# A change to a kernel

A Trainium2 kernel in raw Bass. Each change is traced through the code before it is run; then its result is given, and at the end why.

## The inputs

From the reference program:

~~~python
kernel_name = 'mk_macaron_d2_jaxref_r4_067d3d'
~~~

The reference program's inputs, by name, type and shape:

~~~text
L0_attn_x: float32 [2, 2048, 256]
L0_attn_Wq: float32 [256, 256]
L0_attn_bq: float32 [256]
L0_attn_Wk: float32 [256, 256]
L0_attn_bk: float32 [256]
L0_attn_Wv: float32 [256, 256]
L0_attn_bv: float32 [256]
L0_attn_Wo: float32 [256, 256]
L0_attn_bo: float32 [256]
L0_ffn_gate_weight: float32 [64, 256]
L0_ffn_e_bias: float32 [64]
L0_ffn_w1: float32 [64, 128, 256]
L0_ffn_w2: float32 [64, 256, 128]
L0_ffn_w3: float32 [64, 128, 256]
L0_ffn_shared_gate: float32 [256, 256]
L0_ffn_shared_up: float32 [256, 256]
L0_ffn_shared_down: float32 [256, 256]
L1_attn_Wq1: float32 [256, 256]
L1_attn_Wq2: float32 [256, 256]
L1_attn_Wk1: float32 [256, 256]
L1_attn_Wk2: float32 [256, 256]
L1_attn_Wv: float32 [256, 512]
L1_attn_Wc: float32 [512, 256]
L1_attn_lq1: float32 [16, 16]
L1_attn_lk1: float32 [16, 16]
L1_attn_lq2: float32 [16, 16]
L1_attn_lk2: float32 [16, 16]
L1_ffn_gate_w: float32 [256, 32]
L1_ffn_shared_gate_w: float32 [256, 512]
L1_ffn_shared_up_w: float32 [256, 512]
L1_ffn_shared_down_w: float32 [512, 256]
L1_ffn_routed_gate_w: float32 [32, 256, 512]
L1_ffn_routed_up_w: float32 [32, 256, 512]
L1_ffn_routed_down_w: float32 [32, 512, 256]
~~~

## The kernel

This version passes the check below. Parts that the changes do not touch are left out, as marked.

~~~python
import math
from contextlib import ExitStack
import numpy as np
import concourse.bass as bass
import concourse.mybir as mybir
from concourse.alu_op_type import AluOpType as ALU
ACT = mybir.ActivationFunctionType
AX = mybir.AxisListType
F32 = mybir.dt.float32
F16 = mybir.dt.float16
BF16 = mybir.dt.bfloat16
I32 = mybir.dt.int32
P = 128
B, S, H = 2, 2048, 256
T = B * S
NT = T // P
BLK = 512
NB = T // BLK
TPB = BLK // P
HC = H // P
EPS = 1e-5
NEG_BIG = -3.0e38
ds = bass.ds
E0, K0, NG0, TG0, CAP, F0 = 64, 8, 8, 4, 256, 128
PER_G = E0 // NG0
S0 = CAP // P
E1, F1 = 32, 512
NS1 = T // P + E1
ROW0 = H + E0
ROW1 = H + 1
DUMMY = T
# ... lines 32 to 42 stand in the diff
    def step(self, ins):
        ins.then_inc(self.sem, 1)
        self.n = self.n + 1
    def wait(self):
        self.eng.wait_ge(self.sem, self.n)
    def link(self, ins):
        self.step(ins)
        self.wait()
class Scope:
    retired = []
    def __init__(self, nc, name):
        self.nc, self.name, self.stack, self.sems = nc, name, ExitStack(), []
    def __enter__(self):
        self.stack.__enter__()
        return self
    def __exit__(self, *a):
        if self.sems:
            for s in Scope.retired:
                self.nc.release_semaphore(s)
            Scope.retired = self.sems
            nums = sorted(s.num for s in self.sems)
            first = nums[0]
            for n, after in zip(nums, nums[1:] + [None]):
                if after != n + 1:
                    self.nc.gpsimd.sem_clear(range(first, n + 1))
                    first = after
        return self.stack.__exit__(*a)
    def sb(self, name, shape, dt=F32):
        return self.stack.enter_context(self.nc.sbuf_tensor(f"{self.name}_{name}", shape, dt))
    def ps(self, name, shape, dt=F32):
        return self.stack.enter_context(self.nc.psum_tensor(f"{self.name}_{name}", shape, dt))
    def sem(self, name):
        self.sems.append(self.nc.alloc_semaphore(f"{self.name}_{name}"))
        return self.sems[-1]
def norm_phase(nc, name, x, xnT, ident, rows=None, width=0, gate=None, E=0, logits=None):
    with Scope(nc, name) as sc:
        stats = sc.sb("stats", [P, NT * 6])
        mean = sc.sb("mean", [P, NT])
        var = sc.sb("var", [P, NT])
        tmp = sc.sb("tmp", [P, NT])
        rstd = sc.sb("rstd", [P, NT])
        xn = sc.sb("xn", [P, 2, TPB * H])
        zero = sc.sb("zero", [P, 512])
        psT = sc.ps("psT", [P, 2, HC, BLK])
        s_stat, s_c, s_var, s_std = sc.sem("stat"), sc.sem("chain"), sc.sem("var"), sc.sem("std")
        s_xn, s_tr, s_xnT = sc.sem("xn"), sc.sem("transposed"), sc.sem("xnT")
        s_rows = [sc.sem(f"rows{u}") for u in range(2)]
        s_zero, s_zrow = sc.sem("zero"), sc.sem("zero_rows")
        if gate is not None:
# ... lines 92 to 98 stand in the diff
            @block.sync
            def _(sp):
                if gate is not None:
                    sp.dma_start(gate_sb[:], gate).then_inc(s_gate, 16)
                if rows is not None:
                    sp.wait_ge(s_zero, 1)
                    sp.dma_start(rows[DUMMY:DUMMY + P, :], zero[:, 0:width]).then_inc(s_zrow, 16)
                    with sp.Fori(0, NB // 2) as i:
                        for u in range(2):
                            sp.wait_ge(s_xn, 2 * i + u + 1)
                            sp.dma_start(
                                rows[ds(i * 2 * BLK + u * BLK, BLK), 0:H].rearrange("(j p) h -> p j h", p=P),
                                xn[:, u, :].rearrange("p (j h) -> p j h", h=H)).then_inc(s_rows[u], 16)
                    for u in range(2):
                        sp.wait_ge(s_rows[u], 16 * (NB // 2))
                    sp.wait_ge(s_zrow, 16)
                if gate is not None:
                    sp.wait_ge(s_gate, 16)
            @block.vector
            def _(dve):
                nc.vector.memset(zero[:], 0.0).then_inc(s_zero, 1)
                with dve.Fori(0, NT // 4) as i:
                    for j in range(4):
                        last = nc.vector.bn_stats(stats[:, ds((i * 4 + j) * 6, 6)], x[:, ds((i * 4 + j) * H, H)])
                    last.then_inc(s_stat, 1)
                dve.wait_ge(s_stat, NT // 4)
                c = Chain(dve, s_c)
                c.step(nc.vector.tensor_tensor(mean[:], st[:, :, 1], st[:, :, 4], ALU.add))
                c.step(nc.vector.tensor_tensor(tmp[:], st[:, :, 1], st[:, :, 4], ALU.subtract))
                c.link(nc.vector.tensor_tensor(var[:], st[:, :, 2], st[:, :, 5], ALU.add))
                c.step(nc.vector.tensor_scalar(mean[:], mean[:], 0.5, None, ALU.mult))
                c.link(nc.vector.scalar_tensor_tensor(rstd[:], tmp[:], 0.25, tmp[:], ALU.mult, ALU.mult))
                c.link(nc.vector.scalar_tensor_tensor(tmp[:], var[:], 1.0 / H, rstd[:], ALU.mult, ALU.add))
                nc.vector.tensor_scalar(var[:], tmp[:], EPS, None, ALU.add).then_inc(s_var, 1)
                dve.wait_ge(s_std, 1)
                c.link(nc.vector.reciprocal(rstd[:], tmp[:]))
# ... lines 135 to 203 stand in the diff
        for j in range(TPB):
            for m in range(2):
# ... lines 206 to 242 stand in the diff
    R["psU"] = sc.ps("psU", [P, 2, BLK])
    R["psD"] = sc.ps("psD", [P, TPB, H])
    R["sg"] = sc.sb("sg", [P, 2, 2, BLK])
    R["su"] = sc.sb("su", [P, 2, 2, BLK])
    R["h"] = sc.sb("h", [P, 2, 2, BLK])
    R["sd"] = sc.sb("sd", [P, 2, TPB, H])
    for n in ("g", "u", "silu", "uc", "h", "d", "dc", "add"):
        R["s_" + n] = sc.sem("sh_" + n)
    return R
def positions(nc, dve, c, sel, ce, pos, running, psP, psC, s_pos, s_posread, E, sel_total=None):
    per = BLK // E
    c.link(nc.vector.memset(ce[:, 0:E], 0.0))
    for r in range(NT // per):
        dve.wait_ge(s_pos, r + 1)
        for j in range(per):
            t = r * per + j
            c.link(nc.vector.tensor_tensor(ce[:, (t + 1) * E:(t + 2) * E], ce[:, t * E:(t + 1) * E],
                                           psC[:, j * E:(j + 1) * E], ALU.add))
        nc.vector.tensor_tensor(pos[:, r * BLK:(r + 1) * BLK], ce[:, r * BLK:(r + 1) * BLK], psP[:],
                                ALU.add).then_inc(s_posread, 1)
    dve.wait_ge(s_posread, NT // per)
def positions_pe(nc, pe, selh, tri, ones, psP, psC, s_sel, s_pos, s_posread, E):
    pe.wait_ge(s_sel, 1)
    for r in range(NT * E // BLK):
# ... lines 267 to 271 left out
def invert_dve(nc, dve, R, K, NCOL):
    with dve.Fori(0, NT // TU) as i:
        dve.wait_ge(R["s_oh_used"], i * TU)
        for tt in range(TU):
            for k in range(K):
                r, j = tt * K + k, (i * TU + tt) * K + k
                nc.vector.tensor_scalar(R["ohp"][:, r, :], R["iota"][:, 0:P], R["pf"][:, ds(j, 1)], None,
                                        ALU.is_equal)
                last = nc.vector.tensor_scalar(R["ohc"][:, r, 0:NCOL], R["iota"][:, 0:NCOL],
                                               R["cf"][:, ds(j, 1)], R["code"][:, ds(i * TU + tt, 1)],
                                               ALU.is_equal, ALU.mult)
            last.then_inc(R["s_oh"], 1)
def invert_pe(nc, pe, R, K, NCOL):
    def tile(t, tt, first=False, final=False):
        pe.wait_ge(R["s_oh"], t + 1)
        for k in range(K):
            r = tt * K + k
            mm = nc.tensor.matmul(R["psI"][:, 0:NCOL], R["ohp"][:, r, :], R["ohc"][:, r, 0:NCOL],
                                  start=(first and k == 0), stop=(final and k == K - 1), skip_group_check=True)
        mm.then_inc(R["s_oh_used"], 1)
    for tt in range(TU):
        tile(tt, tt, first=(tt == 0))
    with pe.Fori(1, NT // TU - 1) as i:
# ... lines 295 to 298 left out
def slot_table(nc, dve, c, R, t1, t2, idx, NCOL):
# ... lines 300 to 303 left out
    c.link(nc.vector.scalar_tensor_tensor(t1, raw, float(T // 2), t1, ALU.add, ALU.subtract))
    c.link(nc.vector.scalar_tensor_tensor(t1, t1, R["dummy"][:, 0:1], t2, ALU.subtract, ALU.mult))
    c.link(nc.vector.tensor_scalar(idx, t1, R["dummy"][:, 0:1], None, ALU.add))
# ... lines 307 to 312 left out
def route0_phase(nc, name, D, C, x, xnT, logits, rows, acc, idx):
    N = NT * E0
    with Scope(nc, name) as sc:
        wg, wu, wd = (sc.sb(n, [P, HC, H]) for n in ("wg", "wu", "wd"))
        R = shared_res(sc, 1, x, xnT, wg, wu, wd)
# ... lines 318 to 325 left out
        s_w, s_sc, s_c, s_sel, s_pos, s_pr, s_wn, s_z, s_zd, s_wr, s_acc = (
            sc.sem(n) for n in ("w", "sc", "chain", "sel", "pos", "posread", "wn", "z", "zd", "wr", "acc"))
        ce = scv[:]
        R.update(psI=psP, ohp=sc.sb("ohp", [P, TU * K0, P], F16), ohc=sc.sb("ohc", [P, TU * K0, P], F16),
                 iota=C["iota_h"], code=C["code"], dummy=C["dummy"], pf=sc.sb("pf", [P, NT * K0]),
                 cf=sc.sb("cf", [P, NT * K0]), s_oh=sc.sem("oh"), s_oh_used=sc.sem("oh_used"))
        si = sc.sb("si", [P, NT * K0], I32)
        sa, sb_ = sc.sb("sa", [P, NT * K0], I32), sc.sb("sb", [P, NT * K0], I32)
        with nc.Block() as block:
            @block.sync
            def _(sp):
# ... lines 337 to 348 left out
                sp.wait_ge(R["s_add"], NB)
# ... lines 350 to 358 left out
            def _(act):
                nc.scalar.activation(scv[:], logits[:], ACT.Sigmoid).then_inc(s_sc, 1)
# ... lines 361 to 369 left out
            def _(dve):
# ... lines 371 to 376 left out
                c.link(v.tensor_tensor(te(sfc[:]), te(scv[:]), bias[:].unsqueeze(1).broadcast_to((P, NT, E0)), ALU.add))
# ... lines 378 to 393 left out
                c.link(v.tensor_tensor(gs[:], src[:, 0:n], src[:, n:2 * n], ALU.add))
# ... lines 395 to 400 left out
                c.link(v.tensor_tensor(pair(w2), pair(w2), low, ALU.mult))
                c.link(v.tensor_tensor(w1[:], w1[:], w2[:], ALU.add))
                c.link(v.tensor_reduce(te(gm[:], NG0), pair(w1), AX.X, ALU.add))
                c.link(v.tensor_scalar(gm[:], gm[:], TG0 - 0.5, None, ALU.is_lt))
                c.link(v.tensor_tensor(w1[:].rearrange("p (g k) -> p g k", k=PER_G), q,
                                       gm[:].unsqueeze(2).broadcast_to((P, NT * NG0, PER_G)), ALU.mult))
# ... lines 407 to 415 left out
                c.link(v.tensor_tensor(w1[:], scv[:], sel[:], ALU.mult))
                c.link(v.tensor_reduce(rs[:], te(w1[:]), AX.X, ALU.add))
                c.link(v.tensor_scalar(rs[:], rs[:], 1e-20, None, ALU.add))
                c.link(v.reciprocal(rs[:], rs[:]))
                c.link(v.tensor_scalar(rs[:], rs[:], 0.5 * 2.5, None, ALU.mult))
                v.tensor_tensor(te(wn[:]), te(w1[:]), rs[:].unsqueeze(2).broadcast_to((P, NT, E0)),
                                ALU.mult).then_inc(s_wn, 1)
                positions(nc, dve, c, sel, cebuf(scv, w2), pos, None, psP, psC, s_pos, s_pr, E0)
                c.step(v.scalar_tensor_tensor(w1[:], pos[:], float(CAP), sel[:], ALU.is_lt, ALU.mult))
                c.link(v.tensor_tensor(te(pos[:]), te(pos[:]), C["ecol1"][:].unsqueeze(1).broadcast_to((P, NT, E0)), ALU.add))
                c.link(v.tensor_tensor(pos[:], pos[:], w1[:], ALU.mult))
                for t in range(NT):
                    last = v.max(m8[:, t * 8:t * 8 + 8], pos[:, t * E0:(t + 1) * E0])
                c.link(last)
                c.link(v.tensor_scalar(m8[:], m8[:], -1.0, None, ALU.add))
                split_slots(nc, c, m8[:], si[:], (sa[:], sb_[:]), R["pf"][:], R["cf"][:])
                invert_dve(nc, dve, R, K0, P)
                slot_table(nc, dve, c, R, w1[:, 0:P], w2[:, 0:P], idx[:], P)
def cebuf(a, b):
    return _Two(a, b)
class _Two:
    def __init__(self, a, b):
        self.a, self.b = a, b
    def __getitem__(self, k):
# ... lines 440 to 459 stand in the diff
    with Scope(nc, name) as sc:
        w = sc.sb("w", [P, RING, WF])
        ix = sc.sb("ix", [P, RING, S0], I32)
        g = sc.sb("g", [P, RING, S0, ROW0])
        xe = sc.sb("xe", [P, 2, HC, CAP])
        sg = sc.sb("sg", [P, 2, CAP])
        h = sc.sb("h", [P, 2, CAP])
        y = sc.sb("y", [P, RING, S0, H])
        x2 = sc.sb("x2", [P, NT * H])
        psX = sc.ps("psX", [P, 2, HC, CAP])
        psH = sc.ps("psH", [P, 2, 2, CAP])
        psY = sc.ps("psY", [P, 2, S0, H])
        s_w = [sc.sem(f"w{u}") for u in range(RING)]
        s_ix, s_xt, s_xe, s_h, s_sg, s_hh, s_y, s_yw, s_l = (
            sc.sem(n) for n in ("ix", "xt", "xe", "h", "sg", "hh", "y", "yw", "l"))
        with nc.Block() as block:
            @block.sync
            def _(sp):
                def load(n, u, k, first, last):
                    after(sp, s_y, n, RING, first)
                    sp.dma_start(w[:, u, :], D["L0_w"][ds(n, 1)].rearrange("e p f -> p (e f)")).then_inc(s_w[u], 16)
                rings_of(sp, E0, load)
                for a in range(S0):
                    sp.wait_ge(s_s[a], s0 + 16 * E0)
# ... lines 484 to 487 left out
            def _(pool):
                LEAD = RING - 1
                bound = pool.to_reg(T + P - 1)
                def gather(n, u):
                    nc.gpsimd.tensor_copy(ix[:, u, :], idx[:, ds(n * S0, S0)]).then_inc(s_ix, 1)
                    wait_apart(pool, s_ix, n + 1)
                    for a in range(S0):
                        nc.gpsimd.indirect_dma_start(
                            out=g[:, u, a, :], out_offset=None, in_=rows,
                            in_offset=bass.IndirectOffsetOnAxis(ap=ix[:, u, a:a + 1], axis=0),
                            bounds_check=bound, oob_is_err=True).then_inc(s_g[u], 16)
                def expert(n, u, k, first, last):
                    wait_apart(pool, s_yw, n + 1)
                    for a in range(S0):
                        if first is None or first or run:
                            wait_apart(pool, s_s[a], s0 + n * 16)
                        nc.gpsimd.indirect_dma_start(
                            out=acc[a], out_offset=bass.IndirectOffsetOnAxis(ap=ix[:, u, a:a + 1], axis=0),
                            in_=y[:, u, a, :], in_offset=None,
                            bounds_check=bound, oob_is_err=True, compute_op=ALU.add).then_inc(s_s[a], 16)
                    if last is None or last > LEAD:
                        gather(n + LEAD, (u + LEAD) % RING)
                for u in range(LEAD):
                    gather(u, u)
                rings_of(pool, E0, expert)
            @block.tensor
            def _(pe):
                def transposes(n, u, k, first):
                    pe.wait_ge(s_g[u], g0 + 16 * S0 * k)
                    after(pe, s_xe, n, 2, first)
                    for a in range(S0):
                        for c in range(HC):
                            last = nc.tensor.transpose(psX[:, u % 2, c, a * P:(a + 1) * P],
                                                       g[:, u, a, c * P:(c + 1) * P], ident[:])
                    last.then_inc(s_xt, 1)
                def down(n, u, first):
                    pe.wait_ge(s_hh, n + 1)
                    after(pe, s_yw, n, 2, first)
                    for a in range(S0):
                        last = nc.tensor.matmul(psY[:, u % 2, a, :], h[:, u % 2, a * P:(a + 1) * P],
                                                w[:, u, 2 * HC * F0:], start=True, stop=True)
                    last.then_inc(s_y, 1)
                def expert(n, u, k, first, last):
# ... lines 531 to 535 left out
                    for m in range(2):
                        for c in range(HC):
                            lhs = w[:, u, (m * HC + c) * F0:(m * HC + c + 1) * F0]
                            mm = nc.tensor.matmul(psH[:, u % 2, m, :], lhs, xe[:, u % 2, c, :],
                                                  start=(c == 0), stop=(c == HC - 1))
                    mm.then_inc(s_h, 1)
# ... lines 542 to 547 left out
            def _(act):
                def copy_rows(n, u, first):
                    act.wait_ge(s_xt, n + 1)
                    after(act, s_h, n, 2, first)
                    nc.scalar.copy(xe[:, u % 2], psX[:, u % 2]).then_inc(s_xe, 1)
                def expert(n, u, k, first, last):
                    if last != 1:
                        copy_rows(n + 1, (u + 1) % RING, moved(first, 1))
                    act.wait_ge(s_h, n + 1)
                    after(act, s_hh, n, 2, first)
                    nc.scalar.activation(sg[:, u % 2, :], psH[:, u % 2, 0, :], ACT.Silu).then_inc(s_sg, 1)
# ... lines 559 to 561 left out
            def _(dve):
# ... lines 563 to 569 left out
                def expert(n, u, k, first, last):
                    dve.wait_ge(s_sg, n + 1)
                    after(dve, s_y, n, 2, first)
                    nc.vector.tensor_tensor(h[:, u % 2, :], sg[:, u % 2, :], psH[:, u % 2, 1, :],
                                            ALU.mult).then_inc(s_hh, 1)
# ... lines 575 to 580 left out
def route1_phase(nc, name, D, C, x, xnT, logits, rows, eid, idx, dest):
    N = NT * E1
    with Scope(nc, name) as sc:
        wg, wu = (sc.sb(n, [P, HC, F1]) for n in ("wg", "wu"))
        wd = sc.sb("wd", [P, F1 // P, H])
        R = shared_res(sc, 2, x, xnT, wg, wu, wd)
# ... lines 587 to 594 left out
        s_w, s_top, s_score, s_c, s_sel, s_pos, s_pr, s_wr = (
            sc.sem(n) for n in ("w", "top", "score", "chain", "sel", "pos", "posread", "wr"))
        R.update(psI=psP, ohp=sc.sb("ohp", [P, TU, P], F16), ohc=sc.sb("ohc", [P, TU, NS1], F16),
                 iota=C["iota_h"], code=C["code"], dummy=C["dummy"], pf=sc.sb("pf", [P, NT]),
                 cf=sc.sb("cf", [P, NT]), s_oh=sc.sem("oh"), s_oh_used=sc.sem("oh_used"))
        sa, sb_ = sc.sb("sa", [P, NT], I32), sc.sb("sb", [P, NT], I32)
        with nc.Block() as block:
# ... lines 602 to 611 left out
            def _(pool):
                shared_pool(nc, pool, R, 0, 2 * NB)
                pool.wait_ge(R["s_add"], 2 * NB)
# ... lines 615 to 627 left out
            def _(dve):
# ... lines 629 to 636 left out
                v.tensor_scalar(km[:], top[:], 0.0, None, ALU.mult).then_inc(s_top, 1)
# ... lines 638 to 662 left out
WR = 4
def experts1_phase(nc, name, D, C, x, rows, yd, eid, idx, dest, ident, s_g, s_r, run):
    g0, r0 = run * 16 * (NS1 // RING), run * 16 * (NT // 8)
    FC = F1 // P
    with Scope(nc, name) as sc:
# ... lines 668 to 673 left out
        sg = sc.sb("sg", [P, 2, FC, P])
# ... lines 675 to 678 left out
        psG = sc.ps("psG", [P, 2, FC, P])
        psU = sc.ps("psU", [P, 2, FC, P])
        psY = sc.ps("psY", [P, 2, BLK])
        s_w = [sc.sem(f"w{u}") for u in range(WR)]
        s_o = [sc.sem(f"o{u}") for u in range(4)]
        s_ix, s_gs, s_xt, s_xe, s_gp, s_up, s_sg, s_hh, s_y, s_yc, s_x = (
            sc.sem(n) for n in ("ix", "gs", "xt", "xe", "gp", "up", "sg", "hh", "y", "yc", "x"))
        quarter = lambda k, u: k * (RING // 4) + (u // 4 + 1 - RING // 4)
        with nc.Block() as block:
            @block.sync
            def _(sp):
                def store(n, u):
                    sp.wait_ge(s_yc, n + 1)
                    sp.dma_start(yd[ds(n * P, P), :], y[:, u % 4, :]).then_inc(s_o[u % 4], 16)
# ... lines 693 to 704 left out
            def _(pool):
                bound = pool.to_reg(T + P - 1)
                def half(i, v):
                    own = slice(v * RING // 2, (v + 1) * RING // 2)
                    nc.gpsimd.tensor_copy(ix[:, own], idx[:, ds(i * RING + v * RING // 2, RING // 2)]).then_inc(s_ix, 1)
                    wait_apart(pool, s_ix, 2 * i + v + 1)
                    for u in range(RING)[own]:
                        nc.gpsimd.indirect_dma_start(
                            out=g[:, u, :], out_offset=None, in_=rows,
                            in_offset=bass.IndirectOffsetOnAxis(ap=ix[:, u:u + 1], axis=0),
                            bounds_check=bound, oob_is_err=True).then_inc(s_g[u], 16)
                for v in range(2):
                    half(0, v)
                with pool.Fori(1, NS1 // RING) as i:
                    for v in range(2):
                        pool.wait_ge(s_gs, (i - 1) * RING + (v + 1) * RING // 2)
# ... lines 721 to 731 left out
            def _(pe):
                def transposes(n, u, first):
                    pe.wait_ge(s_gs, n + 1)
                    after(pe, s_xe, n, 2, first)
                    for c in range(HC):
                        last = nc.tensor.transpose(psX[:, u % 2, c * P:(c + 1) * P],
                                                   gs[:, u % 4, c * P:(c + 1) * P], ident[:])
                    last.then_inc(s_xt, 1)
                def down(n, u, first):
                    pe.wait_ge(s_hh, n + 1)
                    after(pe, s_yc, n, 2, first)
                    for m in range(FC):
                        last = nc.tensor.matmul(psY[:, u % 2, 0:H], h[:, u % 2, m, :], wd[:, u % WR, m, :],
                                                start=(m == 0), stop=(m == FC - 1))
                    last.then_inc(s_y, 1)
                def tile(n, u, k, first, last):
# ... lines 748 to 752 left out
                    for ps, w, done in ((psG, wg, s_gp), (psU, wu, s_up)):
                        for m in range(FC):
                            for c in range(HC):
                                mm = nc.tensor.matmul(ps[:, u % 2, m, :], w[:, u % WR, c, m * P:(m + 1) * P],
                                                      xe[:, u % 2, c, :], start=(c == 0), stop=(c == HC - 1))
                        mm.then_inc(done, 1)
# ... lines 759 to 764 left out
            def _(act):
                def copy_rows(n, u, first):
                    act.wait_ge(s_xt, n + 1)
                    after(act, s_up, n, 2, first)
                    nc.scalar.copy(xe[:, u % 2].rearrange("p c s -> p (c s)"), psX[:, u % 2, 0:H]).then_inc(s_xe, 1)
                def copy_result(n, u, k, first):
# ... lines 771 to 773 left out
                    nc.scalar.copy(y[:, u % 4, :], psY[:, u % 2, 0:H]).then_inc(s_yc, 1)
                def tile(n, u, k, first, last):
# ... lines 776 to 779 left out
                    nc.scalar.activation(sg[:, u % 2], psG[:, u % 2], ACT.Silu).then_inc(s_sg, 1)
# ... lines 781 to 786 left out
            def _(dve):
                def scale(n, u, k, first):
                    dve.wait_ge(s_g[u], g0 + 16 * k)
                    after(dve, s_xt, n, 4, first)
                    nc.vector.tensor_scalar(gs[:, u % 4, :], g[:, u, 0:H], g[:, u, H:H + 1], None,
                                            ALU.mult).then_inc(s_gs, 1)
                def tile(n, u, k, first, last):
# ... lines 794 to 798 left out
                    nc.vector.tensor_tensor(h[:, u % 2], sg[:, u % 2], psU[:, u % 2], ALU.mult).then_inc(s_hh, 1)
# ... lines 800 to 802 left out
                for t in range(NT):
                    dve.wait_ge(s_r[t % 8], r0 + 16 * (t // 8 + 1))
                    xt = x[:, t * H:(t + 1) * H]
                    nc.vector.scalar_tensor_tensor(xt, r[:, t % 8, :], 0.5, xt, ALU.mult, ALU.add).then_inc(s_x, 1)
# ... lines 807 to 809 left out
KT = S // P
# ... lines 811 to 813 left out
def project_phase(nc, name, D, xnT, mats, wv, vbias, lv, vd, center):
# ... lines 815 to 818 left out
    with Scope(nc, name) as sc:
# ... lines 820 to 828 left out
        ps = sc.ps("ps", [P, 2, BLK])
        psV = sc.ps("psV", [P, 2, BLK])
        s_w, s_vw, s_mm, s_t, s_c, s_r, s_lo, s_vm, s_vs, s_vi = (
            sc.sem(n) for n in ("w", "vw", "mm", "t", "chain", "r", "lo", "vm", "vs", "vi"))
        s_out = [sc.sem(f"out{u}") for u in range(2)]
        s_vd = [sc.sem(f"vd{u}") for u in range(2)]
# ... lines 835 to 837 left out
        with nc.Block() as block:
            @block.sync
            def _(sp):
# ... lines 841 to 845 left out
                sp.dma_start(wv_sb[:].rearrange("p (c v) -> p c v", c=HC), wv).then_inc(s_w, 16)
                for b in range(B):
                    with sp.Fori(0, QB) as i:
                        for k, (m, half) in enumerate(units):
                            sp.wait_ge(s_lo, (b * QB + i) * nu + k + 1)
# ... lines 851 to 858 left out
                for u in range(2):
                    sp.wait_ge(s_out[u], 16 * (NB * nu // 2))
# ... lines 861 to 883 left out
            def _(act):
                act.wait_ge(s_w, 16 * nw)
                if vbias is not None:
                    for m, (_w, _b, scale) in enumerate(mats):
                        nc.scalar.activation(bias[:, 2 * m:2 * m + 2], bias[:, 2 * m:2 * m + 2], ACT.Copy,
                                             scale=scale).then_inc(s_vi, 1)
# ... lines 890 to 901 left out
            def _(dve):
# ... lines 903 to 915 left out
                for b in range(B):
                    with dve.Fori(0, QB) as i:
                        for k, (m, half) in enumerate(units):
# ... lines 919 to 924 left out
                            nc.vector.tensor_tensor(res[:, u, :], t32[:, u, :], lev[:, u, 0], ALU.subtract).then_inc(s_c, 1)
                            dve.wait_ge(s_c, base + n * 2 + 2)
                            nc.vector.tensor_copy(lev[:, u, 1], res[:, u, :]).then_inc(s_r, 1)
                for t in range(NT):
# ... lines 929 to 935 left out
                    else:
                        nc.vector.tensor_tensor(vs[:, u, :, 0:VH], src, vb[:].rearrange("p (h v) -> p h v", h=NHEAD),
                                                ALU.add).then_inc(s_vs, 1)
            @block.gpsimd
            def _(pool):
                for b in range(B):
                    with pool.Fori(0, QB) as i:
                        for k, (m, half) in enumerate(units):
                            n = (b * QB + i) * nu + k
                            pool.wait_ge(s_r, n + 1)
                            nc.gpsimd.tensor_tensor(lev[:, k % 2, 2], res[:, k % 2, :], lev[:, k % 2, 1],
                                                    ALU.subtract).then_inc(s_lo, 1)
# ... lines 948 to 969 left out
        first, last = HV * A_FIRST, HV * A_LAST
# ... lines 971 to 982 left out
def attention_phase(nc, name, D, C, lvq, lvk, vd, yT, sums, sgn, maps, qc, kc, F, MR):
# ... lines 984 to 992 left out
    ring = ("A", "M", "C")
    with Scope(nc, name) as sc:
# ... lines 995 to 1007 left out
        s_ld = [[sc.sem(f"ld{s}{g}") for g in range(2)] for s in range(2)]
        s_v = [sc.sem(f"v{s}") for s in range(2)]
        s_m = [sc.sem(f"m{s}") for s in range(2)]
        s_yo = [sc.sem(f"yo{s}") for s in range(2)]
        s_sd, s_sm, s_rd, s_rec = ([sc.sem(f"{n}{s}") for s in range(2)] for n in ("sd", "sm", "rd", "rec"))
        s_b, s_exp, s_av, s_oev, s_af, s_ar, s_c, s_L, s_mT, s_k, s_rc, s_z, s_yn = (
            sc.sem(n) for n in ("b", "exp", "av", "oev", "afull", "aread", "chain", "L", "mT", "k", "rc", "z", "yn"))
# ... lines 1015 to 1035 left out
        with nc.Block() as block:
            @block.sync
            def _(sp):
                def load(st, s):
                    for g in range(2):
# ... lines 1041 to 1045 left out
                        for n in (3, 2, 1):
                            for h, hh in enumerate(range(HV)[own]):
                                rows = ds(r0 + h * DH, DH)
                                sp.dma_start(qx[at:at + n * DH, s, hh, :],
                                             lq[3 - n, rows, :].unsqueeze(0).broadcast_to((n, DH, S))).then_inc(s_ld[s][g], 16)
                                sp.dma_start(kx[at:at + n * DH, s, hh, :], lk[0:n, rows, :]).then_inc(s_ld[s][g], 16)
# ... lines 1052 to 1057 left out
                    sp.dma_start(vx[:, s].rearrange("p k c -> p (k c)"), vd[ds(st, 1)].rearrange("g p c -> p (g c)")).then_inc(s_v[s], 16)
                def store_maxima(s, count):
                    sp.wait_ge(s_mT, count)
# ... lines 1061 to 1064 left out
                def divide(st, s, use):
# ... lines 1066 to 1077 left out
                    if two:
                        for Q in range(QB):
                            sp.wait_ge(s_yn, st * QB + Q + 1)
                            sp.dma_start(yT[ds(st * YR, YR), Q * BLK:(Q + 1) * BLK], yo[0:YR, Q % 2, :]).then_inc(s_yo[Q % 2], 16)
                    else:
                        sp.wait_ge(s_z, st + 1)
                        sp.dma_start(yT[ds(st * YR, YR), :], rec[:, s, :]).then_inc(s_yo[s], 16)
                def body(st, s, use, prev, nxt, load2, before):
                    if nxt:
                        store_maxima(1 - s, st + 2)
                    if load2:
                        sp.wait_ge(s_av, (st + 1) * NU)
                        load(st + 2, s)
                    divide(st, s, use)
# ... lines 1092 to 1098 left out
            def _(pool):
                def body(st, s, use, prev, nxt, load2, before):
                    pool.wait_ge(s_rec[s], 16 * HV * (use + 1))
                    nc.gpsimd.tensor_tensor(rec[:, s, :], osb[:, s, :], rec[:, s, :], ALU.mult).then_inc(s_z, 1)
                steps_of(pool, body)
            @block.tensor
            def _(pe):
# ... lines 1106 to 1167 left out
                def body(st, s, use, prev, nxt, load2, before):
                    pe.wait_ge(s_v[s], 16 * (use + 1))
                    pe.wait_ge(s_m[s], 16 * HV * (use + 1))
                    play(step_order(two, prev, nxt), st, s, before, (1 - s, use + s, st + 2))
# ... lines 1172 to 1175 left out
            def _(act):
                def body(st, s, use, prev, nxt, load2, before):
                    for j, (Q, kt) in enumerate(UNITS):
                        off = P * max(kt - Q * (BLK // P), 0)
                        act.wait_ge(s_av, st * NU + max(j - 1, 0))
                        for hh in range(HV):
                            n = HV * j + hh
                            act.wait_ge(s_b, st * (HV * NU) + n + 1)
                            nc.scalar.activation(pr[:, j % 2, hh, off:BLK], psB[:, n % 3, off:BLK],
                                                 ACT.Exp).then_inc(s_exp, 1)
                steps_of(act, body)
            @block.vector
            def _(dve):
                v = nc.vector
                def play(order, st, s, use, base, nxt):
                    slots = ring_slots(order)
                    for k, a in order:
# ... lines 1193 to 1223 left out
                        elif k == "K":
# ... lines 1225 to 1227 left out
                            if two:
                                dve.wait_ge(s_k, st)
                                v.tensor_scalar(last, last, sgn[:, ds(st - 1, 1)], None, ALU.mult).then_inc(s_rc, 1)
# ... lines 1231 to 1238 left out
                def body(st, s, use, prev, nxt, load2, before):
                    play(step_order(two, prev, nxt), st, s, use, before, (1 - s, use + s, st + 2, use + s, prev))
# ... lines 1241 to 1243 left out
def output_phase(nc, name, D, C, x, yT, wo, scale, norm):
    NCH = B * NHEAD * VW // B // P
    with Scope(nc, name) as sc:
# ... lines 1247 to 1249 left out
        sd = sc.sb("sd", [P, NCH, BLK])
# ... lines 1251 to 1253 left out
        s_w, s_mm, s_x, s_sq, s_nm, s_sd, s_yn, s_e, s_c = (sc.sem(n) for n in ("w", "mm", "x", "sq", "nm", "sd", "yn", "e", "c"))
        s_y = [sc.sem(f"y{u}") for u in range(2)]
        with nc.Block() as block:
# ... lines 1257 to 1266 left out
            def _(act):
                if norm:
                    act.wait_ge(s_e, 1)
                    for b in range(B):
                        with act.Fori(0, QB // 2) as i:
                            for u in range(2):
# ... lines 1273 to 1278 left out
                                nc.scalar.activation(sd[:], psN[:], ACT.Sqrt, bias=eps[:, 0:1]).then_inc(s_sd, 1)
            @block.vector
            def _(dve):
                nc.vector.memset(eps[:], EPS).then_inc(s_e, 1)
                for b in range(B):
                    with dve.Fori(0, QB // 2) as i:
                        for u in range(2):
                            n = b * QB + 2 * i + u
                            if norm:
                                dve.wait_ge(s_sd, n + 1)
                                nc.vector.reciprocal(sd[:], sd[:]).then_inc(s_c, 1)
                                dve.wait_ge(s_c, n + 1)
                                nc.vector.tensor_tensor(y[:, u], y[:, u], sd[:], ALU.mult).then_inc(s_yn, 1)
                            dve.wait_ge(s_mm, n + 1)
                            xb = x[:, ds((2 * i + u) * (TPB * H) + b * KT * H, TPB * H)]
                            nc.vector.scalar_tensor_tensor(xb, psO[:, u].rearrange("p j h -> p (j h)"), scale, xb,
                                                           ALU.mult, ALU.add).then_inc(s_x, 1)
# ... lines 1296 to 1317 left out
def lambda_phase(nc, name, D, C, sgn):
    steps = sgn.shape[-1]
    with Scope(nc, name) as sc:
# ... lines 1321 to 1323 left out
        s_v, s_c, s_e = sc.sem("v"), sc.sem("chain"), sc.sem("exp")
# ... lines 1325 to 1355 left out
def constants():
# ... lines 1357 to 1366 left out
    f = dict(
        ident=np.eye(P), code=np.where(t < T // 2, t - T // 2, t - T // 2 + 1).reshape(NT, P).T,
# ... lines 1369 to 1394 left out
def constants_phase(nc, sc, si, D, x):
    f, h, b = sc.sb("cf", list(D["c_f32"].shape)), sc.sb("ch", [P, P], F16), sc.sb("cb", list(D["c_bf16"].shape), BF16)
    s_in = si.sem("inputs")
# ... lines 1398 to 1404 left out
    C = {"iota_h": h[:]}
# ... lines 1406 to 1411 left out
def store_phase(nc, sc, x, out):
    s_out = sc.sem("out")
# ... lines 1414 to 1418 left out
def macaron_kernel(nc, D, out):
# ... lines 1420 to 1426 left out
    with Scope(nc, "all") as sc:
# ... lines 1428 to 1430 left out
        with Scope(nc, "in") as si:
            C = constants_phase(nc, sc, si, D, x)
        def experts0(n, run):
            with Scope(nc, n) as f:
                idx = f.sb("idx", [P, E0 * S0], I32)
                with Scope(nc, n + "f") as g:
                    xnT, logits = g.sb("xnT", [P, HC, T]), g.sb("logits", [P, NT * E0])
# ... lines 1438 to 1440 left out
        def experts1(n, run):
            with Scope(nc, n) as f:
                idx, eid, dest = f.sb("idx", [P, NS1], I32), f.sb("eid", [P, NS1], I32), f.sb("dest", [P, NT], I32)
                with Scope(nc, n + "f") as g:
                    xnT, logits = g.sb("xnT", [P, HC, T]), g.sb("logits", [P, NT * E1])
# ... lines 1446 to 1449 left out
        with Scope(nc, "b") as f:
            xnT = f.sb("xnT", [P, HC, T])
# ... lines 1452 to 1458 left out
        with Scope(nc, "e") as g:
            sgn = g.sb("sgn", [P, B * NHEAD // 2])
            lambda_phase(nc, "el", D, C, sgn[:])
            with Scope(nc, "ef") as f:
                xnT = f.sb("xnT", [P, HC, T])
# ... lines 1464 to 1515 left out
~~~

## The check

Each version is built for the chip and then run in the instruction-level simulator with its race detector on. The run must end, and the outputs must be finite and agree with the reference within bounds. A version can fail by a data race, a semaphore race, a deadlock, NaN or inf, wrong values, a read of memory that it has not written, or a refusal by the build. The simulator fills memory that was never written with NaN and refuses most reads of bytes that still belong to an earlier tile.

## Change 1, to the kernel above

~~~diff
--- before.py
+++ after.py
@@ -32,11 +32,29 @@
 NHEAD, DH = 16, 16
 SLOPES = [(2.0 ** -0.5) * (2.0 ** -0.5) ** i for i in range(NHEAD)]
 LAMBDA_INIT = 0.8 - 0.6 * math.exp(-0.3 * (2 - 1))
-def wait_apart(eng, sem, count):
+def wait_apart(eng, sem, count, *more):
+    waits = [(sem, count)] + ([more] if more else [])
     if not isinstance(count, int):
-        count = eng.to_reg(count)
+        waits = [(s, eng.to_reg(c)) for s, c in waits]
         eng.wait_ge(sem, 1)
-    eng.wait_ge(sem, count)
+    for s, c in waits:
+        eng.wait_ge(s, c)
+RING = 8
+def rings_of(eng, count, body, ring=RING, start=0):
+    i0, i1 = start // ring, count // ring
+    for u in range(ring):
+        body(start + u, u, i0 + 1, start + u, None)
+    if i1 - i0 > 2:
+        with eng.Fori(i0 + 1, i1 - 1) as i:
+            for u in range(ring):
+                body(i * ring + u, u, i + 1, None, None)
+    for u in range(ring):
+        body(count - ring + u, u, i1, None, ring - u)
+def after(eng, sem, n, lag, first, count=lambda k: k):
+    if first is None or first >= lag:
+        eng.wait_ge(sem, count(n - lag + 1))
+def moved(first, d):
+    return None if first is None else first + d
 class Chain:
     def __init__(self, eng, sem, base=0):
         self.eng, self.sem, self.n = eng, sem, base
@@ -92,7 +110,7 @@
             gate_sb = sc.sb("gate", [P, HC, E])
             lgT = sc.sb("lgT", [E, 2, BLK])
             psL = sc.ps("psL", [E, 2, BLK])
-            psR = sc.ps("psR", [P, 2, TPB * E])
+            psR = sc.ps("psR", [P, 2, BLK])
             s_gate, s_lg, s_lgT, s_lr, s_lo = (sc.sem(n) for n in ("gate", "lg", "lgT", "lr", "lo"))
         st = stats[:].rearrange("p (t s) -> p t s", s=6)
         with nc.Block() as block:
@@ -135,69 +153,85 @@
                 c.link(nc.vector.tensor_tensor(tmp[:], rstd[:], rstd[:], ALU.mult))
                 c.link(nc.vector.scalar_tensor_tensor(tmp[:], var[:], -0.5, tmp[:], ALU.mult, ALU.mult))
                 c.link(nc.vector.scalar_tensor_tensor(rstd[:], tmp[:], 1.5, rstd[:], ALU.add, ALU.mult))
-                with dve.Fori(0, NB // 2) as i:
-                    for u in range(2):
-                        dve.wait_ge(s_tr, 2 * i + u - 1 + 0) if False else None
-                        dve.wait_ge(s_tr, 2 * i + u)
-                        if rows is not None:
-                            dve.wait_ge(s_rows[u], i * 16)
-                        for j in range(TPB):
-                            t = (2 * i + u) * TPB + j
-                            last = nc.vector.tensor_scalar(xn[:, u, j * H:(j + 1) * H], x[:, ds(t * H, H)],
-                                                           mean[:, ds(t, 1)], rstd[:, ds(t, 1)],
-                                                           ALU.subtract, ALU.mult)
-                        last.then_inc(s_xn, 1)
-                        if gate is not None:
-                            n = 2 * i + u
-                            dve.wait_ge(s_lg, n + 1)
-                            nc.vector.tensor_copy(lgT[:, u, :], psL[:, u, :]).then_inc(s_lgT, 1)
-                            dve.wait_ge(s_lr, n + 1)
-                            nc.vector.tensor_copy(logits[:, ds((2 * i + u) * TPB * E, TPB * E)],
-                                                  psR[:, u, :]).then_inc(s_lo, 1)
+                def normalise(n, u, k, first):
+                    after(dve, s_tr, n, 2, first)
+                    if rows is not None and k is not None:
+                        dve.wait_ge(s_rows[u], (k - 1) * 16)
+                    for j in range(TPB):
+                        t = n * TPB + j
+                        last = nc.vector.tensor_scalar(xn[:, u, j * H:(j + 1) * H], x[:, ds(t * H, H)],
+                                                       mean[:, ds(t, 1)], rstd[:, ds(t, 1)],
+                                                       ALU.subtract, ALU.mult)
+                    last.then_inc(s_xn, 1)
+                def copy_logits(n, u):
+                    dve.wait_ge(s_lr, n + 1)
+                    nc.vector.tensor_copy(logits[:, ds(n * TPB * E, TPB * E)], psR[:, u, 0:TPB * E]).then_inc(s_lo, 1)
+                def block_(n, u, k, first, last):
+                    if last is None or last > 2:
+                        normalise(n + 2, u, k + 1, moved(first, 2))
+                    if gate is not None and first != 0:
+                        copy_logits(n - 1, 1 - u)
+                for n in range(2):
+                    normalise(n, n, 1, n)
+                rings_of(dve, NB, block_, 2)
+                if gate is not None:
+                    copy_logits(NB - 1, 1)
             @block.scalar
             def _(act):
                 act.wait_ge(s_var, 1)
                 nc.scalar.activation(tmp[:], var[:], ACT.Sqrt).then_inc(s_std, 1)
-                with act.Fori(0, NB // 2) as i:
-                    for u in range(2):
-                        act.wait_ge(s_tr, 2 * i + u + 1)
-                        nc.scalar.copy(xnT[:, :, ds((2 * i + u) * BLK, BLK)], psT[:, u, :, :]).then_inc(s_xnT, 1)
+                def block_(n, u, k, first, last):
+                    act.wait_ge(s_tr, n + 1)
+                    nc.scalar.copy(xnT[:, :, ds(n * BLK, BLK)], psT[:, u, :, :]).then_inc(s_xnT, 1)
+                    if gate is not None and first != 0:
+                        copy_product(n - 1, 1 - u, moved(first, -1))
+                def copy_product(n, u, first):
+                    act.wait_ge(s_lg, n + 1)
+                    after(act, s_lr, n, 2, first)
+                    nc.scalar.copy(lgT[:, u, :], psL[:, u, :]).then_inc(s_lgT, 1)
+                rings_of(act, NB, block_, 2)
+                if gate is not None:
+                    copy_product(NB - 1, 1, None)
             @block.tensor
             def _(pe):
                 if gate is not None:
                     pe.wait_ge(s_gate, 16)
-                with pe.Fori(0, NB // 2) as i:
-                    for u in range(2):
-                        n = 2 * i + u
-                        pe.wait_ge(s_xn, n + 1)
-                        pe.wait_ge(s_xnT, n - u)
-                        for j in range(TPB):
-                            for c in range(HC):
-                                last = nc.tensor.transpose(psT[:, u, c, j * P:(j + 1) * P],
-                                                           xn[:, u, j * H + c * P:j * H + (c + 1) * P], ident[:])
-                        last.then_inc(s_tr, 1)
-                        if gate is not None:
-                            pe.wait_ge(s_xnT, n + 1)
-                            for c in range(HC):
-                                last = nc.tensor.matmul(psL[:, u, :], gate_sb[:, c, :], xnT[:, c, ds(n * BLK, BLK)],
-                                                        start=(c == 0), stop=(c == HC - 1))
-                            last.then_inc(s_lg, 1)
-                            wait_apart(pe, s_lgT, n + 1)
-                            for j in range(TPB):
-                                last = nc.tensor.transpose(psR[:, u, j * E:(j + 1) * E],
-                                                           lgT[:, u, j * P:(j + 1) * P], ident[0:E, 0:E])
-                            last.then_inc(s_lr, 1)
+                def transposes(n, u, first):
+                    pe.wait_ge(s_xn, n + 1)
+                    after(pe, s_xnT, n, 2, first)
+                    for j in range(TPB):
+                        for c in range(HC):
+                            last = nc.tensor.transpose(psT[:, u, c, j * P:(j + 1) * P],
+                                                       xn[:, u, j * H + c * P:j * H + (c + 1) * P], ident[:])
+                    last.then_inc(s_tr, 1)
+                def product(n, u, first):
+                    pe.wait_ge(s_xnT, n + 1)
+                    after(pe, s_lgT, n, 2, first)
+                    for c in range(HC):
+                        last = nc.tensor.matmul(psL[:, u, :], gate_sb[:, c, :], xnT[:, c, ds(n * BLK, BLK)],
+                                                start=(c == 0), stop=(c == HC - 1))
+                    last.then_inc(s_lg, 1)
+                def to_tokens(n, u, first):
+                    wait_apart(pe, s_lgT, n + 1, *((s_lo, n - 1) if first is None or first >= 2 else ()))
+                    for j in range(TPB):
+                        last = nc.tensor.transpose(psR[:, u, j * E:(j + 1) * E],
+                                                   lgT[:, u, j * P:(j + 1) * P], ident[0:E, 0:E])
+                    last.then_inc(s_lr, 1)
+                def block_(n, u, k, first, last):
+                    if last != 1:
+                        transposes(n + 1, 1 - u, moved(first, 1))
+                    if gate is not None:
+                        product(n, u, first)
+                        if first != 0:
+                            to_tokens(n - 1, 1 - u, moved(first, -1))
+                transposes(0, 0, 0)
+                rings_of(pe, NB, block_, 2)
+                if gate is not None:
+                    to_tokens(NB - 1, 1, None)
+def unit_of(R, n, u, k):
+    return (n, 0) if R["nh"] == 1 else (k - 1, u)
 def shared_pe(nc, pe, R, n0, n1):
-    nh, w_g, w_u, w_d, xnT, h = R["nh"], R["w_g"], R["w_u"], R["w_d"], R["xnT"], R["h"]
-    def gate_up(n, u, block, half):
-        for ps, w, freed, done in ((R["psG"], w_g, R["s_silu"], R["s_g"]), (R["psU"], w_u, R["s_uc"], R["s_u"])):
-            pe.wait_ge(freed, n)
-            for m in range(2):
-                col = (2 * half + m) * P
-                for c in range(HC):
-                    last = nc.tensor.matmul(ps[:, m, :], w[:, c, col:col + P], xnT[:, c, ds(block * BLK, BLK)],
-                                            start=(c == 0), stop=(c == HC - 1))
-            last.then_inc(done, 1)
+    w_g, w_u, w_d, xnT, h = R["w_g"], R["w_u"], R["w_d"], R["xnT"], R["h"]
     def down(n, u, half):
         pe.wait_ge(R["s_h"], n + 1)
         pe.wait_ge(R["s_dc"], n)
@@ -206,37 +240,54 @@
                 last = nc.tensor.matmul(R["psD"][:, j, :], h[:, u, m, j * P:(j + 1) * P], w_d[:, 2 * half + m, :],
                                         start=(m == 0), stop=(m == 1))
         last.then_inc(R["s_d"], 1)
-    with pe.Fori(n0 // 2, n1 // 2) as i:
-        for u in range(2):
-            n = 2 * i + u
-            block, half = (n, 0) if nh == 1 else (i, u)
-            gate_up(n, u, block, half)
+    def unit(n, u, k, first, last):
+        block, half = unit_of(R, n, u, k)
+        for ps, w, freed, done in ((R["psG"], w_g, R["s_silu"], R["s_g"]), (R["psU"], w_u, R["s_uc"], R["s_u"])):
+            pe.wait_ge(freed, n)
+            for m in range(2):
+                col = (2 * half + m) * P
+                for c in range(HC):
+                    mm = nc.tensor.matmul(ps[:, m, :], w[:, c, col:col + P], xnT[:, c, ds(block * BLK, BLK)],
+                                          start=(c == 0), stop=(c == HC - 1))
+            mm.then_inc(done, 1)
+        if first != n0:
+            down(n - 1, 1 - u, 0 if R["nh"] == 1 else 1 - u)
+        if last == 1:
             down(n, u, half)
+    rings_of(pe, n1, unit, 2, n0)
 def shared_act(nc, act, R, n0, n1):
-    with act.Fori(n0 // 2, n1 // 2) as i:
-        for u in range(2):
-            n = 2 * i + u
-            act.wait_ge(R["s_g"], n + 1)
-            act.wait_ge(R["s_h"], n - u)
-            nc.scalar.activation(R["sg"][:, u], R["psG"][:], ACT.Silu).then_inc(R["s_silu"], 1)
-            act.wait_ge(R["s_u"], n + 1)
-            nc.scalar.copy(R["su"][:, u], R["psU"][:]).then_inc(R["s_uc"], 1)
-            act.wait_ge(R["s_d"], n + 1)
-            act.wait_ge(R["s_add"], n - u)
-            nc.scalar.activation(R["sd"][:, u], R["psD"][:], ACT.Copy, scale=0.5).then_inc(R["s_dc"], 1)
+    def copy_down(n, u, first):
+        act.wait_ge(R["s_d"], n + 1)
+        after(act, R["s_add"], n, 2, first)
+        nc.scalar.activation(R["sd"][:, u], R["psD"][:], ACT.Copy, scale=0.5).then_inc(R["s_dc"], 1)
+    def unit(n, u, k, first, last):
+        act.wait_ge(R["s_g"], n + 1)
+        after(act, R["s_h"], n, 2, first)
+        nc.scalar.activation(R["sg"][:, u], R["psG"][:], ACT.Silu).then_inc(R["s_silu"], 1)
+        act.wait_ge(R["s_u"], n + 1)
+        nc.scalar.copy(R["su"][:, u], R["psU"][:]).then_inc(R["s_uc"], 1)
+        if first != n0:
+            copy_down(n - 1, 1 - u, moved(first, -1))
+        if last == 1:
+            copy_down(n, u, None)
+    rings_of(act, n1, unit, 2, n0)
 def shared_pool(nc, pool, R, n0, n1):
-    with pool.Fori(n0 // 2, n1 // 2) as i:
-        for u in range(2):
-            n = 2 * i + u
-            block = n if R["nh"] == 1 else i
-            pool.wait_ge(R["s_silu"], n + 1)
-            pool.wait_ge(R["s_uc"], n + 1)
-            nc.gpsimd.tensor_tensor(R["h"][:, u], R["sg"][:, u], R["su"][:, u], ALU.mult).then_inc(R["s_h"], 1)
-            wait_apart(pool, R["s_dc"], n + 1)
-            pool.wait_ge(R["s_add"], n)
-            xb = R["x"][:, ds(block * (TPB * H), TPB * H)]
-            nc.gpsimd.tensor_tensor(xb, xb, R["sd"][:, u].rearrange("p j h -> p (j h)"),
-                                    ALU.add).then_inc(R["s_add"], 1)
+    def add(n, u, block):
+        wait_apart(pool, R["s_dc"], n + 1)
+        pool.wait_ge(R["s_add"], n)
+        xb = R["x"][:, ds(block * (TPB * H), TPB * H)]
+        nc.gpsimd.tensor_tensor(xb, xb, R["sd"][:, u].rearrange("p j h -> p (j h)"),
+                                ALU.add).then_inc(R["s_add"], 1)
+    def unit(n, u, k, first, last):
+        pool.wait_ge(R["s_silu"], n + 1)
+        pool.wait_ge(R["s_uc"], n + 1)
+        after(pool, R["s_d"], n, 2, first)
+        nc.gpsimd.tensor_tensor(R["h"][:, u], R["sg"][:, u], R["su"][:, u], ALU.mult).then_inc(R["s_h"], 1)
+        if first != n0:
+            add(n - 1, 1 - u, unit_of(R, n - 1, 1 - u, k if u else k - 1)[0])
+        if last == 1:
+            add(n, u, unit_of(R, n, u, k)[0])
+    rings_of(pool, n1, unit, 2, n0)
 def shared_res(sc, nh, x, xnT, w_g, w_u, w_d):
     R = dict(nh=nh, x=x, xnT=xnT, w_g=w_g, w_u=w_u, w_d=w_d)
     R["psG"] = sc.ps("psG", [P, 2, BLK])
@@ -440,20 +491,6 @@
         p, s = k
         n = self.a.shape[1]
         return self.b[p, slice(s.start - n, s.stop - n)] if s.start >= n else self.a[p, s]
-RING = 8
-def rings_of(eng, count, body):
-    for u in range(RING):
-        body(u, u, 1, u, None)
-    with eng.Fori(1, count // RING - 1) as i:
-        for u in range(RING):
-            body(i * RING + u, u, i + 1, None, None)
-    for u in range(RING):
-        body(count - RING + u, u, count // RING, None, RING - u)
-def after(eng, sem, n, lag, first, count=lambda k: k):
-    if first is None or first >= lag:
-        eng.wait_ge(sem, count(n - lag + 1))
-def moved(first, d):
-    return None if first is None else first + d
 def experts0_phase(nc, name, D, C, x, rows, acc, idx, ident, s_g, s_s, run):
     WF = 2 * HC * F0 + H
     g0, s0 = run * 16 * S0 * (E0 // RING), run * 16 * E0
~~~

### Trace

1. The diff, hunk by hunk.
 - `wait_apart` takes an optional second pair (semaphore, count).
 - `rings_of`, `after` and `moved` move up the file, and `rings_of` gains `ring` and `start`.
 - `psR` goes from `[P, 2, TPB * E]` to `[P, 2, BLK]`.
 - The norm loops on DVE, ACT and PE become a skewed pipeline over `xn`, `psT`, `xnT`, `psL`, `lgT`, `psR` and `logits`. The `lgT` copy moves from DVE to ACT.
 - `shared_pe`, `shared_act` and `shared_pool` are skewed by one unit over `psG`, `psU`, `psD`, `sg`, `su`, `h`, `sd` and `x`. `unit_of` is new.
 - The old copies of the helpers are removed.

2. `rings_of` with old arguments. For E0 = 64, `i0=0` and `i1=8`: prologue 0..7, `Fori(1, 7)`, epilogue 56..63 with k = 8. That equals the old code. For `rings_of(dve, NB, block_, 2)`, `i1=4`: n = 0,1, then i = 1,2 gives n = 2..5, then n = 6,7 with `last` = 2,1. Each n occurs once. With n0=8, n1=16 the sequence is 8,9; 10..13; 14,15. A segment of only two units would repeat its body. Most calls of `shared_pe` and `shared_act` are left out; the printed pool call is `0, 2 * NB`.

3. `wait_apart` with a pair. `*((s_lo, n - 1) if ... else ())` makes `more` equal to `(s_lo, n-1)`, and `[more]` is a one-pair list. With a register count both counts become registers, then come wait 1, wait `s_lgT`, wait `s_lo`. With int counts the two waits follow directly. Three-argument callers are unchanged.

4. PSUM in the gated norm. `psT` is 2·2·512·4 = 8192 bytes (4 banks), `psL` 4096 (2), `psR` now 4096 (2). The total is 16384 bytes, exactly 8 banks. Does an outer scope hold a bank? The printed outer tensors `idx`, `xnT`, `logits`, `eid`, `dest` and `sgn` are all `sb`. In `experts1_phase`, `psG`, `psU` and `psY` already take 6 banks, and `psX`, whose declaration is left out, comes on top. No printed line uses a ninth bank. Before, with E = 64, both halves of `psR` were in one bank (256 floats each). The split now keeps the DVE read of one half apart from the PE write of the other.

5. DVE in norm. `normalise(0)` and `normalise(1)` skip `s_tr` and wait `s_rows[u] >= 0`. Block 0 calls `normalise(2, 0, 2, 2)`: `s_tr >= 1`, `s_rows[0] >= 16`. Block n = 4 (i=2, k=3) calls `normalise(6, 0, 4, None)`: `s_tr >= 5`, `s_rows[0] >= 48`, which are transposes(4) and the stores of 0, 2 and 4. Blocks 6 and 7 normalise nothing. So xn 0..7 are each written once, over a slot that PE and the store DMA have left. Each `s_rows[u]` has one DMA in flight, since the store of n+2 needs `s_xn >= n+3`, which follows that wait.

6. PE in norm. `transposes(0,0,0)` and `transposes(1,1,1)` need no freed `psT`. `transposes(2,0,2)` waits `s_xnT >= 1`, and in the middle `transposes(5)` waits `s_xnT >= 4`, the copy of block 3 from the same slot. Block 7 has `last` 1 and issues none, so 0..7 are covered. `product(n)` waits `s_xnT >= n+1` for its data and `s_lgT >= n-1` for `psL[:, u]`. `to_tokens(0,0,0)` waits `s_lgT >= 1` only. In the loop at i=1, `to_tokens(1,1,None)` waits `s_lgT >= 2` and `s_lo >= 0`, which is harmless. `to_tokens(7,1,None)` waits 8 and 6, so `psR[1]` of block 5 has been read.

7. ACT in norm. `copy_product(0,0,0)` runs in block 1 after `s_lg >= 1`. `copy_product(5,1,None)` waits `s_lg >= 6` and `s_lr >= 4`, so `to_tokens(3)` has read `lgT[1]`. ACT reading PSUM and writing SBUF is legal. `s_lgT` now has ACT as its only incrementer, `s_lr` PE and `s_lo` DVE. The PE product of n writes bank u of `psL` while ACT reads bank 1-u; the next write of that bank waits for `s_lgT`. No bank is shared without order.

8. Does the norm circle close on itself? PE block n needs `normalise(n+1)` from DVE block n-1, which stands before that block's `copy_logits(n-2)`. The earlier `copy_logits(n-3)` needs `to_tokens(n-3)` in PE block n-2. PE's `s_lgT >= n` needs ACT block n, whose inputs are transposes(n) and product(n-1), both in PE block n-1. ACT's `s_lr >= n-2` is PE block n-2. PE's `s_lo >= n-2` is `copy_logits(n-3)` in DVE block n-2, whose `normalise(n)` needs `s_tr >= n-1`. All edges point backwards. The tails agree: ACT's `copy_product(7)` needs `product(7)`, which precedes `to_tokens(7)`, and DVE's `copy_logits(7)` comes last. With `gate` None only the xn/psT/xnT chain is left.

9. `psR[:, u, 0:TPB * E]` is read in full. The four transposes fill j·E..(j+1)·E, so no unwritten column is read. `logits` gets blocks 0..7 once each.

10. Shared PE. Unit n waits `s_silu >= n` before `psG` and `s_uc >= n` before `psU`, as single buffers need. `down(n-1)` waits `s_h >= n` and `s_dc >= n-1`, so `psD` is free. At the first unit `first == n0` skips the down; the last unit does two. Each accumulation group's two matmuls are adjacent, so no `has_written` clearing falls inside a group.

11. Shared ACT. `sg[u]` and `su[u]` are overwritten after `s_h >= n-1`, so Pool's product of n-2 is complete. `copy_down(n-1)` waits `s_d >= n` and `s_add >= n-2`, so the add of n-3 has left `sd[1-u]`. The flush `copy_down(15,1,None)` waits `s_add >= 14`.

12. Shared Pool. The old code ordered the write of `h[u]` through `s_dc`; now `h` runs ahead of the add. Can it overwrite rows that PE reads? `after(pool, R["s_d"], n, 2, first)` gives `s_d >= n-1`, which is down(n-2), the last reader of that slot. `add` waits `s_dc >= n'+1` and `s_add >= n'`, so two adds to one x block are ordered, meeting the Trainium skill's GPSIMD page rule that consecutive Pool instructions are no barrier.

13. Indices for nh = 2. At n=3 (k=2, u=1), `add(2, 0, ...)` uses k=2, block 1, correct. At n=4 (k=3, u=0), `add(3, 1, ...)` uses k-1 = 2, block 1, correct. PE's half for down(3) is 1-u = 1, correct. Final add(15): k=8, block 7. For nh = 1, block = n.

14. Cycle in the shared part. PE down(n-1) needs Pool h(n-1), which needs ACT unit n-1 and down(n-3). Pool's add(n-2) before h(n) needs `s_dc >= n-1`, which is `copy_down(n-2)` in ACT unit n-1, fed by down(n-2) in PE unit n-1. ACT then needs `s_add >= n-3`. All are earlier. If PE were cut into segments, its early flush asks for h(n) and `s_dc >= n`. ACT's unsegmented `copy_down(n-1)` stands in unit n, whose `s_g` PE has already raised, so this closes too.

15. Weighing. No slot reuse lacks a wait and every count resolves. The riskiest new access is Pool's early write of `h[:, u]`, closed by the `s_d` wait. Next is the second `psR` slot, closed by the `s_lo` pair. What remains open are the hidden segment bounds and the exact fill of PSUM. The forecast is a pass.

Verdict before the run: it passes the check (chance of passing: 87 in 100).

### Result

The version passed the check.

## Why change 1 passed

A near version failed with a data race:

~~~text
PsumBankConflict: PSUM bank conflict (core 0): PE WRITE(an_psR) and the earlier DVE READ(an_psR) both use PSUM bank 6, partitions 0-31, and nothing orders them: the earlier instruction is DVE instruction #82 and engine PE is only synchronized with DVE instructions through #81.
Prior Instruction I-389 : DVE TensorCopy wait:S[an_lr]>=6 out=[dt.float32@af_logits_set+1280:[[2048, 128], [1, 256]]] in=[dt.float32@an_psR_set+256:[[512, 128], [1, 256]]]  update:S[an_lo]++1
[cut]
~~~

From that version to this one:

~~~diff
--- before.py
+++ after.py
@@ -33,9 +33,11 @@
 SLOPES = [(2.0 ** -0.5) * (2.0 ** -0.5) ** i for i in range(NHEAD)]
 LAMBDA_INIT = 0.8 - 0.6 * math.exp(-0.3 * (2 - 1))
-def wait_apart(eng, sem, count):
+def wait_apart(eng, sem, count, *more):
+    waits = [(sem, count)] + ([more] if more else [])
     if not isinstance(count, int):
-        count = eng.to_reg(count)
+        waits = [(s, eng.to_reg(c)) for s, c in waits]
         eng.wait_ge(sem, 1)
-    eng.wait_ge(sem, count)
+    for s, c in waits:
+        eng.wait_ge(s, c)
 RING = 8
 def rings_of(eng, count, body, ring=RING, start=0):
@@ -109,5 +111,5 @@
             lgT = sc.sb("lgT", [E, 2, BLK])
             psL = sc.ps("psL", [E, 2, BLK])
-            psR = sc.ps("psR", [P, 2, TPB * E])
+            psR = sc.ps("psR", [P, 2, BLK])
             s_gate, s_lg, s_lgT, s_lr, s_lo = (sc.sem(n) for n in ("gate", "lg", "lgT", "lr", "lo"))
         st = stats[:].rearrange("p (t s) -> p t s", s=6)
@@ -164,11 +166,12 @@
                 def copy_logits(n, u):
                     dve.wait_ge(s_lr, n + 1)
-                    nc.vector.tensor_copy(logits[:, ds(n * TPB * E, TPB * E)], psR[:, u, :]).then_inc(s_lo, 1)
+                    nc.vector.tensor_copy(logits[:, ds(n * TPB * E, TPB * E)], psR[:, u, 0:TPB * E]).then_inc(s_lo, 1)
                 def block_(n, u, k, first, last):
-                    if last != 1:
-                        normalise(n + 1, 1 - u, k + u, moved(first, 1))
+                    if last is None or last > 2:
+                        normalise(n + 2, u, k + 1, moved(first, 2))
                     if gate is not None and first != 0:
                         copy_logits(n - 1, 1 - u)
-                normalise(0, 0, 1, 0)
+                for n in range(2):
+                    normalise(n, n, 1, n)
                 rings_of(dve, NB, block_, 2)
                 if gate is not None:
@@ -210,6 +213,5 @@
                     last.then_inc(s_lg, 1)
                 def to_tokens(n, u, first):
-                    after(pe, s_lo, n, 2, first)
-                    wait_apart(pe, s_lgT, n + 1)
+                    wait_apart(pe, s_lgT, n + 1, *((s_lo, n - 1) if first is None or first >= 2 else ()))
                     for j in range(TPB):
                         last = nc.tensor.transpose(psR[:, u, j * E:(j + 1) * E],
~~~

The tightest place is `psR` between PE's `to_tokens` and DVE's `copy_logits`. In the near version `psR` is `[P, 2, TPB * E]`. With E = 64 each half is 256 floats, so both halves fill one 2 KiB bank.

The message names the DVE read: it waits `an_lr` >= 6, starts at `an_psR_set+256` and is block 5's copy from half 1. The PE write is likely `to_tokens(6)` in half 0. Its `s_lo` wait asks for 5, which covers copies 0 to 4 and protects only reuse of the same half.

Earlier blocks escaped through `s_xn`. PE's `transposes(n + 1)` waited for a `normalise(n + 1)` that DVE issued after `copy_logits(n - 2)`. The last block has no transposes, so PE knew DVE only through `normalise(7)`, likely #81, just before copy #82.

This version normalises two blocks ahead, which removes that accidental order. It is safe because `psR = sc.ps("psR", [P, 2, BLK])` gives each half its own bank, with the read cut to `psR[:, u, 0:TPB * E]`. The same-half write still waits for `s_lo` at `n - 1`.

The kernel before the change had the narrow `psR` too. There DVE itself raised `s_lgT`, after the previous logits copy, and PE waited for it.

The rule, from the Trainium skill's PSUM page and the message, goes by bank and 32-partition quadrant, not by address.

On a chip. No chip run of this version is shown, and a pass in the simulator leaves that open.

The trace in hindsight. Step 4 decided it: it put both old halves in one bank for E = 64 and the new halves in two. Step 6 adds the same-half wait, ending with 8 and 6 for `to_tokens(7,1,None)`. The pass settles, for the simulator, step 4's doubt whether anything holds a ninth bank, and step 14's doubt about the hidden segment bounds. Steps 2, 4 and 14 leaned on left-out lines: the shared calls and the `psX` declaration. Step 15 ranked Pool's `h[:, u]` write above `psR`; the near run shows that the bank split was the line a close version lacked.

To carry over. When a PSUM double buffer's loop is skewed or a copy moves to another engine, check whether the two halves share a bank, and that every pair of accesses by two engines to that bank is ordered, the last block included, where a wait that ordered them by accident may be missing.
